# A change to a kernel

A Trainium2 kernel in raw Bass. Each change is traced through the code before it is run; then its result is given, and at the end why.

## The inputs

From the reference program:

~~~python
kernel_name = 'mk_sandwich_d1_jaxref_r8_98fb61'
~~~

The reference program's inputs, by name, type and shape:

~~~text
L0_attn_x: float32 [1, 2048, 128]
L0_attn_W_hg: float32 [256, 128]
L0_attn_W_out: float32 [128, 128]
L0_ffn_wqkv: float32 [2, 128, 1536]
L0_ffn_q_scale: float32 [2, 64]
L0_ffn_k_scale: float32 [2, 64]
L0_ffn_wo: float32 [2, 512, 128]
L0_ffn_ln_g: float32 [2, 128]
L0_ffn_ln_b: float32 [2, 128]
L0_ffn_w1: float32 [2, 128, 682]
L0_ffn_b1: float32 [2, 682]
L0_ffn_w2: float32 [2, 341, 128]
L0_ffn_b2: float32 [2, 128]
~~~

## The kernel

This version passes the check below. Parts that the changes do not touch are left out, as marked.

~~~python
from contextlib import ExitStack
import numpy as np
import concourse.bass as bass
from concourse import mybir
F32 = mybir.dt.float32
F32R = mybir.dt.float32r
BF16 = mybir.dt.bfloat16
I32 = mybir.dt.int32
ALU = mybir.AluOpType
ACT = mybir.ActivationFunctionType
AX = mybir.AxisListType
P = 128
DIM = 128
N = 2048
HEADS, DH, WINDOW = 8, 64, 64
INNER = HEADS * DH
PAIRS = HEADS // 2
HID = int(DIM * 4 * 2 / 3)
DEPTH = 2
TILES = N // P
GT = 4
GROUPS = TILES // GT
GTOK = GT * P
LAST = DEPTH * GROUPS
CHUNKS = [(0, 128), (128, 128), (256, HID - 256)]
TAIL = HID - 256
TABW = 4 * DH
MASKED = -1.0e30
LN_EPS = 1e-5
NORM_FLOOR = 1e-24
RSQRT_SEED = 0x5F3759DF
CHAIN = {0: 5, 1: 6}
def rotary_tables():
    half = np.arange(0, DH, 2, dtype=np.float32)
    inv = (np.float32(1.0) / np.power(np.float32(10000.0), half / np.float32(DH))).astype(np.float32)
    t = np.arange(N, dtype=np.float32)
    freqs = (t[:, None] * inv[None, :]).astype(np.float32).astype(np.float64)
    base = ((half + np.float32(0.4 * DH)) / np.float32(1.4 * DH)).astype(np.float32).astype(np.float64)
    power = (t.astype(np.float64) - N // 2) / float(WINDOW // 2)
    scale = base[None, :] ** power[:, None]
    cos, sin = np.cos(freqs), np.sin(freqs)
    both = lambda a, b: np.concatenate([a, b], axis=1)
# ... lines 43 to 45 left out
def constant_block():
    r, c = np.arange(P)[:, None], np.arange(P)[None, :]
    a = r % WINDOW
    band = (c >= a) & (c <= a + WINDOW)
    first = band & (c >= WINDOW)
    m = lambda ok: np.where(ok, 0.0, MASKED)
    return np.concatenate([np.eye(P), m(band), m(first)], axis=1).astype(np.float32)
def sandwich_kernel(nc, x, w_hg_t, w_out_t, wqkv, wo, ln_g, ln_b, w1, b1, w2, b2,
                    tables, head_scales, consts, out):
    ctx = ExitStack()
    with ctx:
        def sb(name, shape, dt=F32):
            return ctx.enter_context(nc.sbuf_tensor(name, shape, dt))
        def sem(name):
            return ctx.enter_context(nc.semaphore(name))
        group_in = nc.dram_tensor("group_in", (LAST, 1 + GTOK, DIM), F32, kind="Internal").ap()
        def tiles_of(ap):
            return ap.rearrange("(k p) d -> p k d", p=P)
        def group_tiles(ap, g):
            return ap[:, GT * g:GT * g + GT, :] if isinstance(g, int) else ap[:, bass.ds(GT * g, GT), :]
        def by_group(ap):
            return ap.rearrange("(g k p) d -> g p k d", k=GT, p=P)
# ... lines 68 to 76 left out
        wqkv_hi = [sb(f"wqkv_hi{l}", [P, 3 * INNER], F32R) for l in range(DEPTH)]
        w1_raw = [sb(f"w1_raw{l}", [P, 2 * HID]) for l in range(DEPTH)]
        w1_hi = [sb(f"w1_hi{l}", [P, 2 * HID], F32R) for l in range(DEPTH)]
        wqkv_lo = [sb(f"wqkv_lo{l}", [P, 3 * INNER], F32R) for l in range(DEPTH)]
        w1_lo = [sb(f"w1_lo{l}", [P, 2 * HID], F32R) for l in range(DEPTH)]
        wo_sb = [sb(f"wo_sb{l}", [P, 4, DIM]) for l in range(DEPTH)]
        w2_sb = [sb(f"w2_sb{l}", [P, 3, DIM]) for l in range(DEPTH)]
# ... lines 84 to 109 left out
        rot = [sb(f"rot{i}", [P, 2 * HEADS, DH]) for i in range(2)]
        q_t = sb("q_t", [P, PAIRS, P])
        k_t = sb("k_t", [P, PAIRS, WINDOW + GTOK])
        v_tok = [sb(f"v_tok{i}", [P, INNER]) for i in range(GT)]
        v_mid = [sb(f"v_mid{i}", [P, INNER]) for i in range(GT)]
# ... lines 115 to 117 left out
        probs = sb("probs", [P, HEADS, P])
        probs_t = sb("probs_t", [P, HEADS, P])
        o_tok = sb("o_tok", [P, INNER])
        o_t = sb("o_t", [P, 4, P])
# ... lines 122 to 124 left out
        h2_t = sb("h2_t", [P, GTOK])
        h2_hi, h2_lo = sb("h2_hi", [P, GTOK], F32R), sb("h2_lo", [P, GTOK], F32R)
        gelu_g = sb("gelu_g", [P, 3, GTOK])
        gated = sb("gated", [P, 3, GTOK])
# ... lines 129 to 133 left out
        bank = [ctx.enter_context(nc.psum_tensor(f"bank{i}", [P, 512], F32)) for i in range(4)]
        upper = ctx.enter_context(nc.psum_tensor("upper", [P, 4, 512], F32))
# ... lines 136 to 140 left out
        misc_bank = bank[7]
        pt_bank = s_bank
        o_bank = bank[2]
        up_bank = [(bank[3], bank[4]), (bank[0], bank[1]), (bank[7], bank[2])]
        ht_bank, h2t_bank = bank[3], bank[4]
        y_bank = bank[3]
# ... lines 147 to 174 left out
        s_done, max_ready, exp_done = sem("s_done"), sem("max_ready"), sem("exp_done")
        pt_done, pt_saved0, pt_saved1 = sem("pt_done"), sem("pt_saved0"), sem("pt_saved1")
        pv_done, o_ready, ot_done, ot_saved = sem("pv_done"), sem("o_ready"), sem("ot_done"), sem("ot_saved")
        wo_done, xa_ready = sem("wo_done"), sem("xa_ready")
        h2_in, carry_in, h2_ready = sem("h2_in"), sem("carry_in"), sem("h2_ready")
        h2t_done, h2t_saved, h2_split = sem("h2t_done"), sem("h2t_saved"), sem("h2_split")
        up_done, gelu_done, gated_done = sem("up_done"), sem("gelu_done"), sem("gated_done")
        down_done, y_read, y_ready = sem("down_done"), sem("y_read"), sem("y_ready")
        out_ready, stored = sem("out_ready"), sem("stored")
        FIRST_LAYER = 32 * GROUPS
# ... lines 185 to 188 left out
        def need(eng, s, value):
            if isinstance(value, int) and value <= 0:
                return
            eng.wait_ge(s, value)
            if eng.engine == mybir.EngineType.SP and not isinstance(value, int):
                settle(eng)
        def settle(eng):
            eng.sem_inc(settled[eng.engine.name], 1)
        class At:
            def __init__(self, G, j, back, layer):
                n = j + 3 - back
                self.t = GT * G + n
                self.slot, self.par, self.group = n % GT, n % 2, G + n // GT
                if isinstance(self.t, int):
                    self.valid = 0 <= self.t < DEPTH * TILES
                    self.layer = self.t // TILES
                    self.first = self.t % TILES == 0
                else:
                    self.valid, self.layer, self.first = True, layer, False
        def passes(eng, body, steps=None):
            body(-1, 0)
            body(0, 0)
# ... lines 211 to 223 left out
            def __init__(self, eng, s):
                self.eng, self.sem, self.base, self.n = eng, s, 0, 0
            def mark(self, ins):
                ins.then_inc(self.sem, 1)
                self.n += 1
            def catch_up(self):
                self.eng.wait_ge(self.sem, self.base + self.n)
            def link(self, ins):
                self.mark(ins)
                self.catch_up()
            def enter(self):
                self.start, self.n = self.base + self.n, 0
            def at(self, i, each):
                self.base, self.each = self.start + i * each, each
            def leave(self, times):
                assert self.n == self.each, f"a pass of the loop has {self.n} steps"
                self.base, self.n = self.start + times * self.each, 0
        def low_pieces(l):
            big = [(wqkv_lo[l], wqkv_raw[l], wqkv_hi[l], slice(n * INNER, (n + 1) * INNER)) for n in range(3)]
            return big + [(w1_lo[l], w1_raw[l], w1_hi[l], slice(n * HID, (n + 1) * HID)) for n in range(2)]
        PIECES = 5
        @block.sync
        def _(sp):
# ... lines 247 to 256 left out
            for l in range(DEPTH):
                sp.dma_start(wo_sb[l][:, :, :], wo[l].rearrange("(c p) d -> p c d", p=P)).then_inc(w_ffn_in, 16)
                sp.dma_start(w2_sb[l][:, 0:2, :], w2[l][0:256].rearrange("(c p) d -> p c d", p=P)).then_inc(w_ffn_in, 16)
                sp.dma_start(w2_sb[l][0:TAIL, 2, :], w2[l][256:HID]).then_inc(w_ffn_in, 16)
                sp.dma_start(w2_sb[l][TAIL:TAIL + 1, 2, :], b2[l:l + 1]).then_inc(w_ffn_in, 16)
                sp.dma_start(lngb[l][:, 0:1], ln_g[l].rearrange("(p a) -> p a", a=1)).then_inc(w_ffn_in, 16)
                sp.dma_start(lngb[l][:, 1:2], ln_b[l].rearrange("(p a) -> p a", a=1)).then_inc(w_ffn_in, 16)
                for part in range(2):
                    for c, (c0, cn) in enumerate(CHUNKS):
                        src = b1[l][part * HID + c0:part * HID + c0 + cn].rearrange("(p a) -> p a", a=1)
                        sp.dma_start(b1_sb[l][0:cn, 3 * part + c:3 * part + c + 1], src).then_inc(w_ffn_in, 16)
            sp.wait_ge(zeros_ready, 1)
            sp.dma_start(group_in[0, 0:1, :], zeros[0:1, :]).then_inc(zero_row, 16)
# ... lines 270 to 273 left out
            def load_group(G):
                need(sp, ht_done, G)
                sp.dma_start(h_tok[:, :, 0:64], tiles_of(group_in[G, 1:1 + GTOK, 0:64])).then_inc(h_in, 16)
                sp.dma_start(h_tok[:, :, 64:128], tiles_of(group_in[G, 0:GTOK, 64:128])).then_inc(h_in, 16)
            def load_tables(G):
                need(sp, tab_ready, GT * G)
                sp.dma_start(tab_raw[:, :, :], tables[G]).then_inc(tab_in, 16)
                sp.dma_start(head_scale[:, :], head_scales[G:G + 1].broadcast_to([P, TABW]) if isinstance(G, int)
                             else head_scales[bass.ds(G, 1), :].broadcast_to([P, TABW])).then_inc(tab_in, 16)
            def load_residual(G, j):
                need(sp, xa_ready, GT * (G - 1) + j + 1)
                sp.dma_start(x_res[:, j, :], group_in[G, 1 + j * P:1 + (j + 1) * P, :]).then_inc(res_in[j], 16)
            def load_h2(F):
                need(sp, xa_ready, GT * F + GT)
                need(sp, early_moved, F + 1)
                sp.dma_start(h2[0:1, :, 64:128], x_attn[P - 1:P, 0:GT, 64:128]).then_inc(h2_in, 16)
                sp.dma_start(h2[:, :, 0:64], x_attn[:, 1:GT + 1, 0:64]).then_inc(h2_in, 16)
                sp.dma_start(h2[1:113, :, 64:128], x_attn[0:112, 1:GT + 1, 64:128]).then_inc(h2_in, 16)
                sp.dma_start(h2[113:128, :, 64:128], x_attn[112:127, 1:GT + 1, 64:128]).then_inc(h2_in, 16)
            def load_carry(F):
                need(sp, h2_in, 64 * (F + 1))
                ends = isinstance(F, int) and F % GROUPS == GROUPS - 1
                last = zeros[P - 1:P, 64:128] if ends else x_attn[P - 1:P, GT, 64:128]
                sp.dma_start(x_attn[P - 1:P, 0, 64:128], last).then_inc(carry_in, 16)
            def store(F, layer):
                if layer == 0:
                    need(sp, y_ready, F + 1)
                    sp.dma_start(tiles_of(group_in[F + GROUPS, 1:1 + GTOK, :]), y[:, :, :]).then_inc(stored, 16)
                    if not (isinstance(F, int) and F == GROUPS - 1):
                        sp.dma_start(group_in[F + GROUPS + 1, 0:1, :], y[P - 1:P, GT - 1, :]).then_inc(stored, 16)
                else:
                    need(sp, out_ready, F - GROUPS + 1)
                    sp.dma_start(by_group(out)[F - GROUPS], y_out[:, :, :]).then_inc(stored, 16)
                need(sp, carry_in, 16 * (F + 1))
            def store_mixed(g):
                sp.dma_start(tiles_of(group_in[g, 1:1 + GTOK, :]), group_tiles(normed, g)).then_inc(xf_stored, 16)
                if not (isinstance(g, int) and g == GROUPS - 1):
                    src = normed[P - 1:P, GT * g + GT - 1, :]
                    sp.dma_start(group_in[g + 1, 0:1, :], src).then_inc(xf_stored, 16)
# ... lines 313 to 355 left out
        def _(pool):
# ... lines 357 to 365 left out
            def low_half(G):
                pool.wait_ge(w_high, 4)
                for lo, raw, hi, n in ((wqkv_lo[1], wqkv_raw[1], wqkv_hi[1], 3 * INNER // 2), (w1_lo[1], w1_raw[1], w1_hi[1], HID)):
                    cols = bass.ds(G * n - n, n)
                    pool.tensor_tensor(lo[:, cols], raw[:, cols], hi[:, cols].bitcast(F32), ALU.subtract).then_inc(w_split, 1)
            def add_mixed(g):
                if 0 < g < GROUPS - 1:
                    pool.wait_ge(mix_act, g)
                else:
                    pool.wait_ge(mix_done, 1 if g == 0 else 2)
                pool.tensor_tensor(group_tiles(x_in, g), group_tiles(x_in, g), group_tiles(normed, g), ALU.add).then_inc(x1_ready, 1)
            def scale_table(G, j):
                pool.wait_ge(tab_in, 32 * (G + 1))
                pool.tensor_tensor(tab[:, j, :], tab_raw[:, j, :], head_scale[:, :], ALU.mult).then_inc(tab_ready, 1)
# ... lines 380 to 383 left out
            def norm_roots(t):
                pool.wait_ge(ss_ready, t + 1)
                settle(pool)
                pool.tensor_scalar(floored[:, 0:2 * HEADS], ss[:, :], NORM_FLOOR, None, ALU.max).then_inc(ss_floored, 1)
                pool.wait_ge(ss_floored, t + 1)
                pool.tensor_tensor(rn[:, 0:2 * HEADS], floored[:, 0:2 * HEADS], minus_half[:, :], ALU.pow).then_inc(rn_ready, 1)
            def deviation_roots(n, variance_in, floored_in, done):
                pool.wait_ge(variance_in, n)
                pool.tensor_tensor(floored[:, 2 * HEADS:], mean_var[:, 0:GT, 1], eps[:, :], ALU.add).then_inc(floored_in, 1)
                pool.wait_ge(floored_in, n)
                pool.tensor_tensor(rn[:, 2 * HEADS:], floored[:, 2 * HEADS:], minus_half[:, 0:GT], ALU.pow).then_inc(done, 1)
            pool.wait_ge(init_done, 5)
            def body(G, layer):
                number = isinstance(G, int)
                for j in range(GT):
# ... lines 399 to 422 left out
                    if cur.valid and cur.slot == 0 and not (number and G < 0):
                        pool.wait_ge(k_saved, t)
                        pool.wait_ge(s_done, 2 * (t - GT + 1))
                        settle(pool)
                        if cur.first:
                            pool.memset(k_t[:, :, 0:WINDOW], 0.0).then_inc(k_carried, 1)
# ... lines 429 to 435 left out
        W_IN = 16 * DEPTH * 12
        @block.tensor
        def _(pe):
            def product3(out_ap, lhs, rhs, lhs_lo, rhs_lo, rhs_lo_ready=None):
                pe.matmul(out_ap, lhs, rhs, start=True, stop=False)
                pe.matmul(out_ap, lhs_lo, rhs, start=False, stop=False)
                if rhs_lo_ready:
                    pe.wait_ge(*rhs_lo_ready)
                return pe.matmul(out_ap, lhs, rhs_lo, start=False, stop=True)
            def mixer_transpose(g):
                need(pe, xn_ready, g + 1)
                for k in range(GT):
                    last = pe.transpose(qt_bank[:, k * P:(k + 1) * P], normed[:, GT * g + k, :], ident)
                last.then_inc(xnt_done, 1)
            def mixer_project(g):
                pe.wait_ge(xnt_hi, g + 1)
                need(pe, sig_done, 3 * g)
                need(pe, hidden_read, g)
                for n, b in enumerate((q_bank, k_bank)):
                    cols = slice(n * P, (n + 1) * P)
                    product3(b[:, :], w_hg_hi[:, cols], act_t_hi[:, :], w_hg_lo[:, cols], act_t_lo[:, :],
                             (xnt_lo, g + 1)).then_inc(hg_done, 1)
            def mixer_out(g):
                pe.wait_ge(scan_done, g + 1)
                for k in range(GT):
                    last = pe.matmul(mix_out[:, g, k * P:(k + 1) * P], scan_h[:, k * P:(k + 1) * P], w_out_sb[:, :],
                                     start=True, stop=True)
                last.then_inc(mixed, 1)
            pe.wait_ge(consts_in, 16)
# ... lines 465 to 474 left out
            pe.wait_ge(mix_done, 2)
            pe.wait_ge(mix_act, GROUPS - 2)
            def transpose_inputs(G):
                if isinstance(G, int) and G == 0:
                    pe.wait_ge(h_first_in, 16 * 5)
                else:
                    pe.wait_ge(h_in, 32 * G)
                for k in range(GT):
                    last = pe.transpose(ht_bank[:, k * P:(k + 1) * P], h_tok[:, k, :], ident)
                last.then_inc(ht_done, 1)
            def transpose_qk(a):
                pe.wait_ge(rot_scaled, a.t + 1)
                for half, (b, ready) in enumerate(((qt_bank, qt_done), (kt_bank, kt_done))):
                    for p in range(PAIRS):
                        h = half * HEADS + 2 * p
                        last = pe.transpose(b[:, p * P:(p + 1) * P], rot[a.par][:, h:h + 2, :].rearrange("p h d -> p (h d)"), ident)
                    last.then_inc(ready, 1)
            def transpose_o(a):
                pe.wait_ge(o_ready, a.t + 1)
                need(pe, xa_ready, a.t)
                for c in range(4):
                    last = pe.transpose(misc_bank[:, c * P:(c + 1) * P], o_tok[:, c * P:(c + 1) * P], ident)
                last.then_inc(ot_done, 1)
            def project_qkv(a):
                pe.wait_ge(ht_hi, a.group + 1)
                pe.wait_ge(ht_lo, a.group + 1)
                need(pe, q_rot, 2 * a.t)
                need(pe, k_rot, 2 * a.t)
                need(pe, squared, 2 * a.t)
                tok = slice(a.slot * P, (a.slot + 1) * P)
                for n, (b, ready) in enumerate(((q_bank, q_done), (k_bank, k_done), (v_bank, v_done))):
                    w = slice(n * INNER, (n + 1) * INNER)
                    if n == 2:
                        need(pe, v_saved, a.t)
                        need(pe, o_ready, a.t - 2)
                    product3(b[:, :], act_t_hi[:, tok], wqkv_hi[a.layer][:, w],
                             act_t_lo[:, tok], wqkv_lo[a.layer][:, w]).then_inc(ready, 1)
            def transpose_probs(a, half):
                pe.wait_ge(exp_done, 2 * a.t + 1 + half)
                for h in range(4 * half, 4 * half + 4):
                    last = pe.transpose(pt_bank[half][:, (h % 4) * P:(h % 4 + 1) * P], probs[:, h, :], ident)
                last.then_inc(pt_done, 1)
            def project_out(a):
                pe.wait_ge(ot_saved, a.t + 1)
                for c in range(4):
                    last = pe.matmul(misc_bank[:, 0:DIM], o_t[:, c, :], wo_sb[a.layer][:, c, :],
                                     start=(c == 0), stop=(c == 3))
                last.then_inc(wo_done, 1)
            def scores(a):
                if a.slot == 0:
                    pe.wait_ge(k_carried, a.group + 1)
                need(pe, pt_saved0, a.t)
                need(pe, pt_saved1, a.t)
                settle(pe)
                for low in (0, 64):
                    for half in range(2):
                        rows = slice(64 * half, 64 * half + 64)
                        pe.matmul(s_bank[half][low:low + 64, :], ident_bf[rows, rows],
                                  mask_bf[1 if a.first and low == 0 else 0][rows, :], start=True, stop=True)
                for p in range(PAIRS):
                    for low in (0, 64):
                        for half in range(2):
                            rows = slice(64 * half, 64 * half + 64)
                            at = a.slot * P + low
                            last = pe.matmul(s_bank[half][low:low + 64, p * P:(p + 1) * P], q_t[rows, p, low:low + 64],
                                             k_t[rows, p, at:at + P], start=False, stop=True, skip_group_check=True)
                            if p == PAIRS - 1 and low == 64:
                                last.then_inc(s_done, 1)
            def mix_values(a):
                pe.wait_ge(pt_saved0, a.t + 1)
                pe.wait_ge(pt_saved1, a.t + 1)
                pe.wait_ge(v_mid_in[a.slot], 32 * (a.group + 1))
                need(pe, o_ready, a.t)
                pe.wait_ge(v_saved, min(a.t + 3, DEPTH * TILES) if isinstance(a.t, int) else a.t + 3)
                for h in range(HEADS):
                    head = 2 * (h % PAIRS) + h // PAIRS
                    cols = slice(head * DH, (head + 1) * DH)
                    for low, v in ((0, v_mid[a.slot]), (64, v_tok[a.slot])):
                        last = pe.matmul(o_bank[low:low + 64, cols], probs_t[:, h, low:low + 64], v[:, cols],
                                         start=True, stop=True)
                last.then_inc(pv_done, 1)
            def transpose_h2(F):
                pe.wait_ge(h2_ready, F + 1)
                for k in range(GT):
                    last = pe.transpose(h2t_bank[:, k * P:(k + 1) * P], h2[:, k, :], ident)
                last.then_inc(h2t_done, 1)
            def feed_forward(F, layer, t_now):
                taken = min(t_now, DEPTH * TILES) if isinstance(F, int) else t_now
                pe.wait_ge(h2t_saved, 2 * F + 1)
                for c, (c0, cn) in enumerate(CHUNKS):
                    if c == 1:
                        pe.wait_ge(q_rot, 2 * taken)
                        pe.wait_ge(k_rot, 2 * taken)
                        pe.wait_ge(squared, 2 * taken)
                    if c == 2:
                        pe.wait_ge(ot_saved, min(t_now - 3, DEPTH * TILES) if isinstance(F, int) else t_now - 3)
                        pe.wait_ge(xa_ready, min(t_now - 4, DEPTH * TILES) if isinstance(F, int) else t_now - 4)
                        pe.wait_ge(o_ready, min(t_now - 2, DEPTH * TILES) if isinstance(F, int) else t_now - 2)
                    for part, b in enumerate(up_bank[c]):
                        w = slice(part * HID + c0, part * HID + c0 + cn)
                        last = product3(b[0:cn, :], w1_hi[layer][:, w], h2_hi[:, :], w1_lo[layer][:, w], h2_lo[:, :],
                                        (h2_split, F + 1) if c == 0 and part == 0 else None)
                    last.then_inc(up_done, 1)
                for c, (c0, cn) in enumerate(CHUNKS):
                    pe.wait_ge(gated_done, 3 * F + c + 1)
                    for k in range(GT):
                        rows = cn + 1 if c == 2 else cn
                        last = pe.matmul(y_bank[:, k * P:(k + 1) * P], gated[0:rows, c, k * P:(k + 1) * P],
                                         w2_sb[layer][0:rows, c, :], start=(c == 0 and k == 0), stop=(c == 2),
                                         skip_group_check=True)
                last.then_inc(down_done, 1)
            pe.wait_ge(init_done, 5)
            pe.wait_ge(const_bf, 3)
            pe.wait_ge(w_ffn_in, W_IN)
            pe.wait_ge(low_split, PIECES)
            transpose_inputs(0)
            def body(G, layer):
                number = isinstance(G, int)
                if number and G == GROUPS - 1:
                    pe.wait_ge(w_high, 2 * DEPTH)
                    pe.wait_ge(w_split, 4)
                for j in range(GT):
                    cur, prev, mid, done, after = (At(G, j, back, layer) for back in range(5))
                    ffn = j == 2 and not (number and G < 1)
                    if cur.valid:
                        project_qkv(cur)
                    if after.valid:
                        project_out(after)
                    if mid.valid:
                        transpose_probs(mid, 0)
                        transpose_probs(mid, 1)
                    if prev.valid:
                        if j == 3:
                            pe.wait_ge(y_read, G + 1)
                        transpose_qk(prev)
                    if done.valid:
                        transpose_o(done)
                    if mid.valid:
                        mix_values(mid)
                    if prev.valid:
                        pe.wait_ge(q_saved, prev.t + 1)
                        pe.wait_ge(k_saved, prev.t + 1)
                    if j == 0 and not (number and not 0 <= G < LAST - 1):
                        transpose_inputs(G + 1)
                    if ffn:
                        transpose_h2(G - 1)
                    if prev.valid:
                        scores(prev)
                    if ffn:
                        feed_forward(G - 1, (G - 1) // GROUPS if number else layer, cur.t + 1 if not number
                                     else min(cur.t + 1, DEPTH * TILES + 4))
            passes(pe, body)
        @block.scalar
        def _(act):
            act.wait_ge(w_mix_in, 32)
            act.copy(w_hg_hi[:, :], w_hg_raw[:, :]).then_inc(w_mix_high, 1)
            def high_parts(l):
                act.wait_ge(w_big_in[l], 32)
                act.copy(wqkv_hi[l][:, :], wqkv_raw[l][:, :]).then_inc(w_high, 1)
                act.copy(w1_hi[l][:, :], w1_raw[l][:, :]).then_inc(w_high, 1)
            def mixer(g):
                act.wait_ge(xnt_done, g + 1)
                need(act, hg_done, 2 * g)
                act.copy(act_t_hi[:, :], qt_bank[:, :]).then_inc(xnt_hi, 1)
                act.wait_ge(hg_done, 2 * g + 2)
                need(act, scan_done, g)
                act.activation(sig_hidden[:, :], q_bank[:, :], ACT.Sigmoid).then_inc(sig_done, 1)
                act.activation(sig_gate[:, :], k_bank[:, :], ACT.Sigmoid).then_inc(sig_done, 1)
                act.activation(coef_a[:, :], k_bank[:, :], ACT.Sigmoid, scale=-1.0).then_inc(sig_done, 1)
            def constants():
                act.wait_ge(consts_in, 16)
                act.copy(ident_bf[:, :], ident).then_inc(const_bf, 1)
                for n, m in enumerate(mask_bf):
                    src = const[:, (n + 1) * P:(n + 2) * P]
                    act.copy(m[:, :].rearrange("p (h k) -> p h k", h=GT),
                             src.unsqueeze(1).broadcast_to([P, GT, P])).then_inc(const_bf, 1)
            mixer(0)
            high_parts(0)
            mixer(1)
            constants()
            mixer(2)
            high_parts(1)
            mixer(3)
            act.wait_ge(w_ffn_in, W_IN)
            def group_normalise(g, src):
                for k in range(GT):
                    t = GT * g + k
                    last = act.activation(normed[:, t, :], src(k), ACT.Identity, bias=shift[:, t:t + 1], scale=rn[:, t:t + 1])
                return last
            act.wait_ge(shift_ready, 1)
            for g in range(1, GROUPS - 1):
                group_normalise(g, lambda k: mix_out[:, g, k * P:(k + 1) * P]).then_inc(mix_act, 1)
            def save_inputs(G):
                act.wait_ge(ht_done, G + 1)
                need(act, v_done, GT * G)
                act.copy(act_t_hi[:, :], ht_bank[:, :]).then_inc(ht_hi, 1)
            save_inputs(0)
            act.wait_ge(shift_ready, 2)
            for g in range(1, GROUPS):
                group_normalise(g, lambda k: x_in[:, GT * g + k, :]).then_inc(xf_ready, 1)
            def exponentials(a, half):
                act.wait_ge(max_ready, 2 * a.t + 1 + half)
                if half == 0:
                    need(act, pt_done, 2 * a.t)
                    need(act, o_ready, a.t - 1)
                for h in range(4 * half, 4 * half + 4):
                    last = act.activation(probs[:, h, :], s_bank[half][:, (h % 4) * P:(h % 4 + 1) * P], ACT.Exp,
                                          bias=neg_max[a.par][:, h:h + 1], accum_out=row_sum[a.par][:, h:h + 1])
                last.then_inc(exp_done, 1)
            def body(G, layer):
                number = isinstance(G, int)
                for j in range(GT):
                    cur, prev, mid, done = (At(G, j, back, layer) for back in range(4))
                    if mid.valid:
                        exponentials(mid, 0)
                        exponentials(mid, 1)
                    if cur.valid:
                        act.wait_ge(v_done, cur.t + 1)
                        need(act, pv_done, cur.t - 3)
                        if not (number and cur.t < GT):
                            moved = At(G, j, 3, layer)
                            act.wait_ge(v_mid_in[moved.slot], 32 * (moved.group + 1))
                        act.copy(v_tok[cur.slot][:, :], v_bank[:, :]).then_inc(v_saved, 1)
                        need(act, ss_ready, cur.t)
                        for n, (b, read) in enumerate(((q_bank, q_rot), (k_bank, k_rot))):
                            act.wait_ge(read, 2 * (cur.t + 1))
                            act.activation(sq[:, n * INNER:(n + 1) * INNER], b[:, :], ACT.Square).then_inc(squared, 1)
                    if mid.valid:
                        act.wait_ge(pt_done, 2 * mid.t + 1)
                        need(act, pv_done, mid.t)
                        act.copy(probs_t[:, 0:4, :], pt_bank[0][:, :].rearrange("p (h t) -> p h t", h=4)).then_inc(pt_saved0, 1)
                        if j == 1:
                            act.wait_ge(pt_done, 2 * mid.t + 2)
                            act.copy(probs_t[:, 4:8, :], pt_bank[1][:, :].rearrange("p (h t) -> p h t", h=4)).then_inc(pt_saved1, 1)
                    if prev.valid:
                        act.wait_ge(qt_done, prev.t + 1)
                        need(act, s_done, 2 * prev.t)
                        act.copy(q_t[:, :, :], qt_bank[:, :].rearrange("p (c t) -> p c t", c=PAIRS)).then_inc(q_saved, 1)
                        act.wait_ge(kt_done, prev.t + 1)
                        if prev.slot == GT - 1:
                            act.wait_ge(k_carried, prev.group + 1)
                        act.copy(k_t[:, :, WINDOW + prev.slot * P:WINDOW + (prev.slot + 1) * P],
                                 kt_bank[:, :].rearrange("p (c t) -> p c t", c=PAIRS)).then_inc(k_saved, 1)
                    if done.valid:
                        act.wait_ge(ot_done, done.t + 1)
                        need(act, wo_done, done.t)
                        act.copy(o_t[:, :, :], misc_bank[:, :].rearrange("p (c t) -> p c t", c=4)).then_inc(ot_saved, 1)
                    if j == 0 and not (number and not 0 <= G < LAST - 1):
                        save_inputs(G + 1)
                    if j == 2 and not (number and G < 1):
                        F = G - 1
                        l = F // GROUPS if number else layer
                        act.wait_ge(h2t_done, F + 1)
                        for dst in (h2_hi, h2_t):
                            act.activation(dst[:, :], h2t_bank[:, :], ACT.Identity, bias=lngb[l][:, 1:2],
                                           scale=lngb[l][:, 0:1]).then_inc(h2t_saved, 1)
                        for c, (c0, cn) in enumerate(CHUNKS):
                            act.wait_ge(up_done, 3 * F + c + 1)
                            act.activation(gelu_g[0:cn, c, :], up_bank[c][1][0:cn, :], ACT.Gelu,
                                           bias=b1_sb[l][0:cn, 3 + c:4 + c]).then_inc(gelu_done, 1)
            passes(act, body)
        @block.vector
        def _(dve):
            steps = Steps(dve, dve_chain)
            link = steps.link
            def newton_seed(cols):
                steps.catch_up()
                steps.mark(dve.tensor_scalar(rn[:, cols].bitcast(I32), nw_x[:, cols].bitcast(I32), -0.5,
                                               float(RSQRT_SEED - 2 ** 30 - 2 ** 22), ALU.mult, ALU.add))
            def cubic_round(cols):
                steps.catch_up()
                link(dve.tensor_tensor(nw_t[:, cols], rn[:, cols], rn[:, cols], ALU.mult))
                link(dve.tensor_tensor(nw_t[:, cols], nw_t[:, cols], nw_x[:, cols], ALU.mult))
                link(dve.scalar_tensor_tensor(nw_t[:, cols], nw_t[:, cols], 5 / 3, nw_t[:, cols], ALU.add, ALU.mult))
                steps.mark(dve.scalar_tensor_tensor(rn[:, cols], nw_t[:, cols], 1.25, rn[:, cols], ALU.add, ALU.mult))
            def newton_square(cols):
                steps.catch_up()
                steps.mark(dve.scalar_tensor_tensor(nw_t[:, cols], rn[:, cols], 27 / 8, rn[:, cols], ALU.mult, ALU.mult))
            def newton_product(cols):
                steps.catch_up()
                steps.mark(dve.tensor_tensor(nw_t[:, cols], nw_t[:, cols], nw_x[:, cols], ALU.mult))
            def newton_update(cols):
                steps.catch_up()
                return dve.scalar_tensor_tensor(rn[:, cols], nw_t[:, cols], 9 / 4, rn[:, cols], ALU.add, ALU.mult)
            def newton_round(cols):
                newton_square(cols)
                newton_product(cols)
                return newton_update(cols)
            def group_stats(g, src):
                for k in range(GT):
                    last = dve.bn_stats(stats[:, GT * g + k, :], src(k))
                return last
            def inverse_deviations(g0, g1):
                cols = slice(GT * g0, GT * g1)
                for t in range(GT * g0, GT * g1):
                    last = dve.bn_aggr(mean_var[:, t, :], stats[:, t, :])
                link(last)
                steps.mark(dve.tensor_scalar(nw_x[:, cols], mean_var[:, cols, 1], LN_EPS, -0.5, ALU.add, ALU.mult))
                newton_seed(cols)
                cubic_round(cols)
                steps.mark(newton_round(cols))
                steps.catch_up()
            def group_shift(g0, g1):
                cols = slice(GT * g0, GT * g1)
                dve.scalar_tensor_tensor(shift[:, cols], mean_var[:, cols, 0], -1.0, rn[:, cols],
                                         ALU.mult, ALU.mult).then_inc(shift_ready, 1)
            def group_normalise(g, src, at=None):
                for k in range(GT):
                    t = GT * (g if at is None else at) + k
                    last = dve.tensor_scalar(normed[:, GT * g + k, :], src(k), mean_var[:, t, 0:1], rn[:, t:t + 1],
                                             ALU.subtract, ALU.mult)
                return last
            def mixer_split(g):
                dve.wait_ge(xnt_hi, g + 1)
                dve.tensor_tensor(act_t_lo[:, :], qt_bank[:, :], act_t_hi[:, :].bitcast(F32), ALU.subtract).then_inc(xnt_lo, 1)
            def low_part(n):
                if n == 0:
                    dve.wait_ge(w_high, 1)
                if n == 3:
                    dve.wait_ge(w_high, 2)
                lo, raw, hi, cols = low_pieces(0)[n]
                dve.tensor_tensor(lo[:, cols], raw[:, cols], hi[:, cols].bitcast(F32), ALU.subtract).then_inc(low_split, 1)
            def mixer_values(g):
                dve.wait_ge(sig_done, 3 * g + 3)
                link(dve.tensor_scalar(sig_hidden[:, :], sig_hidden[:, :], 0.5, None, ALU.min))
                dve.scalar_tensor_tensor(value_b[:, :], q_bank[:, :], 0.0, sig_hidden[:, :], ALU.max, ALU.add).then_inc(hidden_read, 1)
            def mixer_scan(g, carry):
                dve.wait_ge(hidden_read, g + 1)
                link(dve.tensor_tensor(value_b[:, :], value_b[:, :], sig_gate[:, :], ALU.mult))
                need(dve, mixed, g)
                dve.tensor_tensor_scan(scan_h[:, :], coef_a[:, :], value_b[:, :], scan_carry[:, 0:1] if carry else 0.0,
                                       ALU.mult, ALU.add).then_inc(scan_done, 1)
                dve.wait_ge(scan_done, g + 1)
                dve.tensor_copy(scan_carry[:, :], scan_h[:, GTOK - 1:GTOK])
# ... lines 809 to 823 left out
            for g in range(2, GROUPS):
                group_normalise(g, tile_of(g)).then_inc(xn_ready, 1)
            mixer_scan(0, False)
            for g in range(1, GROUPS):
                for n in {1: (0, 1), 2: (2,), 3: (3, 4)}[g]:
                    low_part(n)
                mixer_values(g)
                if g + 1 < GROUPS:
                    mixer_split(g + 1)
                mixer_scan(g, True)
                last = group_stats(g - 1, out_of(g - 1))
            link(last)
# ... lines 836 to 852 left out
            def split_inputs(G):
                dve.wait_ge(ht_hi, G + 1)
                need(dve, v_done, GT * G)
                dve.tensor_tensor(act_t_lo[:, :], ht_bank[:, :], act_t_hi[:, :].bitcast(F32), ALU.subtract).then_inc(ht_lo, 1)
            split_inputs(0)
            def rotate(a):
                dve.wait_ge(tab_ready, a.t + 1)
                need(dve, rot_added, 2 * a.t)
                for n, (b, ready, done) in enumerate(((q_bank, q_done, q_rot), (k_bank, k_done, k_rot))):
                    dve.wait_ge(ready, a.t + 1)
                    src = b[:, :].rearrange("p (h d) -> p h d", h=HEADS)
                    for m, dst in enumerate((rot_cos, rot_sin)):
                        table = tab[:, a.slot, (2 * n + m) * DH:(2 * n + m + 1) * DH]
                        dve.tensor_tensor(dst[:, n * HEADS:(n + 1) * HEADS, :], src,
                                          table.unsqueeze(1).broadcast_to([P, HEADS, DH]), ALU.mult).then_inc(done, 1)
            def sum_squares(a):
                dve.wait_ge(squared, 2 * (a.t + 1))
                need(dve, ss_floored, a.t)
                dve.tensor_reduce(ss[:, :], sq[:, :].rearrange("p (h d) -> p h d", h=2 * HEADS), AX.X, ALU.add).then_inc(ss_ready, 1)
            def variances(src, done):
                settle(dve)
                for k in range(GT):
                    last = dve.bn_stats(stats[:, k, :], src[:, k, :])
                link(last)
                settle(dve)
                for k in range(GT):
                    last = dve.bn_aggr(mean_var[:, k, :], stats[:, k, :])
                last.then_inc(done, 1)
            def normalise_tiles(dst, src, ready, n):
                dve.wait_ge(ready, n)
                for k in range(GT):
                    col = 2 * HEADS + k
                    last = dve.tensor_scalar(dst[:, k, :], src[:, k, :], mean_var[:, k, 0:1], rn[:, col:col + 1],
                                             ALU.subtract, ALU.mult)
                return last
            def save_probs(a):
                dve.wait_ge(pt_done, 2 * a.t + 2)
                need(dve, pv_done, a.t)
                dve.tensor_copy(probs_t[:, 4:8, :], pt_bank[1][:, :].rearrange("p (h t) -> p h t", h=4)).then_inc(pt_saved1, 1)
            def add_residual(a):
                dve.wait_ge(wo_done, a.t + 1)
                if isinstance(a.t, int) and a.t < GT:
                    dve.wait_ge(x_res_first, 16)
                else:
                    dve.wait_ge(res_in[a.slot], 16 * a.group)
                dst = x_early[:, a.slot, :] if a.slot < 2 else x_attn[:, a.slot + 1, :]
                dve.tensor_tensor(dst, misc_bank[:, 0:DIM], x_res[:, a.slot, :], ALU.add).then_inc(xa_ready, 1)
            def row_max(a, half):
                dve.wait_ge(s_done, 2 * a.t + 1 + half)
                need(dve, exp_done, 2 * (a.t - 1))
                src = s_bank[half][:, :].rearrange("p (h k) -> p h k", h=4)
                dve.tensor_reduce(neg_max[a.par][:, 4 * half:4 * half + 4], src, AX.X, ALU.max, negate=True).then_inc(max_ready, 1)
            def invert_sums(a):
                dve.wait_ge(exp_done, 2 * a.t + 2)
                steps.mark(dve.reciprocal(inv_sum[:, :], row_sum[a.par][:, :]))
            def divide_o(a):
                steps.catch_up()
                dve.wait_ge(pv_done, a.t + 1)
                need(dve, ot_done, a.t)
                split = lambda ap: ap.rearrange("p (c f d) -> p f c d", f=2, d=DH)
                inverse = inv_sum[:, :].rearrange("p (f c) -> p f c", f=2).unsqueeze(3).broadcast_to([P, 2, PAIRS, DH])
                dve.tensor_tensor(split(o_tok[:, :]), split(o_bank[:, :]), inverse, ALU.mult).then_inc(o_ready, 1)
            def split_h2(F):
                dve.wait_ge(h2t_saved, 2 * (F + 1))
                dve.tensor_tensor(h2_lo[:, :], h2_t[:, :], h2_hi[:, :].bitcast(F32), ALU.subtract).then_inc(h2_split, 1)
            def gate(F, layer, c, cn):
                dve.wait_ge(gelu_done, 3 * F + c + 1)
                dve.scalar_tensor_tensor(gated[0:cn, c, :], up_bank[c][0][0:cn, :], b1_sb[layer][0:cn, c:c + 1],
                                         gelu_g[0:cn, c, :], ALU.add, ALU.mult).then_inc(gated_done, 1)
            def place_early(G):
                if not (isinstance(G, int) and G >= LAST):
                    dve.wait_ge(xa_ready, GT * G + 2)
                    dve.tensor_copy(x_attn[:, 1:3, :], x_early[:, :, :]).then_inc(early_moved, 1)
            def finish_group(F, layer):
                dve.wait_ge(down_done, F + 1)
                dve.wait_ge(stored, 16 + 32 * F if layer == 0 else FIRST_LAYER)
                add = dve.tensor_tensor(y[:, :, :], y_bank[:, :].rearrange("p (k d) -> p k d", k=GT),
                                        x_attn[:, 1:GT + 1, :], ALU.add)
                add.then_inc(y_read, 1)
                dve.wait_ge(y_read, F + 2)
                dve.wait_ge(carry_in, 16 * (F + 1))
                place_early(F + 1)
                if layer == 0:
                    dve.nop().then_inc(y_ready, 1)
            def body(G, layer):
                number = isinstance(G, int)
                for j in range(GT):
                    cur, prev, mid, done, after = (At(G, j, back, layer) for back in range(5))
                    norm, ffn = (j == n and not (number and G < 1) for n in (1, 2))
                    final = j == 3 and (GROUPS < G != LAST - 1 if number else layer == DEPTH - 1)
                    if mid.valid and j != 3:
                        row_max(mid, 0)
                    if done.valid and j != 3:
                        invert_sums(done)
                    if done.valid and j != 3:
                        divide_o(done)
                    if mid.valid and j != 3:
                        row_max(mid, 1)
                    if cur.valid:
                        rotate(cur)
                    if after.valid:
                        add_residual(after)
                    if j == 0 and number and G == LAST:
                        variances(y, y_var)
                        dve.wait_ge(stored, FIRST_LAYER + 16 * (LAST - 2 - GROUPS))
                        normalise_tiles(y_out, y, y_dev, LAST - 1 - GROUPS).then_inc(y_normed, 1)
                    if mid.valid and j != 1:
                        save_probs(mid)
                    if ffn:
                        normalise_tiles(h2, h2, h2_dev, G).then_inc(h2_ready, 1)
                    if cur.valid:
                        sum_squares(cur)
                    if norm:
                        dve.wait_ge(h2_in, 64 * G)
                        variances(h2, h2_var)
                    if final:
                        variances(y, y_var)
                        need(dve, stored, FIRST_LAYER + 16 * (G - 1 - GROUPS))
                        normalise_tiles(y_out, y, y_dev, G - GROUPS).then_inc(y_normed, 1)
                    if j == 0 and not (number and not 0 <= G < LAST - 1):
                        split_inputs(G + 1)
                    if ffn:
                        split_h2(G - 1)
                    if j == 2:
                        if mid.valid:
                            invert_sums(mid)
                            divide_o(mid)
                        for half in range(2):
                            if prev.valid:
                                row_max(prev, half)
                    if ffn:
                        l = (G - 1) // GROUPS if number else layer
                        for c, (c0, cn) in enumerate(CHUNKS):
                            gate(G - 1, l, c, cn)
                        finish_group(G - 1, l)
                    elif j == 2 and number and G == 0:
                        dve.nop().then_inc(y_read, 1)
                        place_early(0)
            passes(dve, body, steps)
def kernel(L0_attn_x, L0_attn_W_hg, L0_attn_W_out, L0_ffn_wqkv, L0_ffn_q_scale, L0_ffn_k_scale, L0_ffn_wo,
           L0_ffn_ln_g, L0_ffn_ln_b, L0_ffn_w1, L0_ffn_b1, L0_ffn_w2, L0_ffn_b2):
    import concourse.bacc as bacc
    from concourse.bass_utils import run_bass_kernel_spmd
    tables = np.tile(rotary_tables().reshape(GROUPS, GT, P, TABW).transpose(0, 2, 1, 3), (DEPTH, 1, 1, 1))
    q_s, k_s = np.asarray(L0_ffn_q_scale), np.asarray(L0_ffn_k_scale)
    head_scales = np.repeat(np.concatenate([q_s, q_s, k_s, k_s], axis=1), GROUPS, axis=0)
    arrays = {
        "x": np.asarray(L0_attn_x).reshape(N, DIM),
        "w_hg_t": np.asarray(L0_attn_W_hg).T,
        "w_out_t": np.asarray(L0_attn_W_out).T,
        "wqkv": L0_ffn_wqkv, "wo": L0_ffn_wo,
        "ln_g": L0_ffn_ln_g, "ln_b": L0_ffn_ln_b, "w1": L0_ffn_w1, "b1": L0_ffn_b1, "w2": L0_ffn_w2,
        "b2": L0_ffn_b2, "tables": tables, "head_scales": head_scales, "consts": constant_block(),
    }
    arrays = {k: np.ascontiguousarray(v) for k, v in arrays.items()}
    nc = bacc.Bacc("TRN2", target_bir_lowering=False, num_devices=1)
    args = [nc.dram_tensor(k, a.shape, mybir.dt.from_np(a.dtype), kind="ExternalInput").ap() for k, a in arrays.items()]
    out = nc.dram_tensor("out", (N, DIM), F32, kind="ExternalOutput").ap()
    sandwich_kernel(nc, *args, out)
    r = run_bass_kernel_spmd(nc, [arrays], core_ids=[0])
    return r.results[0]["out"].reshape(1, N, DIM)
~~~

## The check

Each version is built for the chip and then run in the instruction-level simulator with its race detector on. The run must end, and the outputs must be finite and agree with the reference within bounds. A version can fail by a data race, a semaphore race, a deadlock, NaN or inf, wrong values, a read of memory that it has not written, or a refusal by the build. The simulator fills memory that was never written with NaN and refuses most reads of bytes that still belong to an earlier tile.

## Change 1, to the kernel above

~~~diff
--- before.py
+++ after.py
@@ -542,11 +542,13 @@
                                 last.then_inc(s_done, 1)
             def mix_values(a):
                 pe.wait_ge(pt_saved0, a.t + 1)
-                pe.wait_ge(pt_saved1, a.t + 1)
                 pe.wait_ge(v_mid_in[a.slot], 32 * (a.group + 1))
                 need(pe, o_ready, a.t)
                 pe.wait_ge(v_saved, min(a.t + 3, DEPTH * TILES) if isinstance(a.t, int) else a.t + 3)
                 for h in range(HEADS):
+                    if h == PAIRS:
+                        pe.wait_ge(pt_saved1, a.t + 1)
+                        settle(pe)
                     head = 2 * (h % PAIRS) + h // PAIRS
                     cols = slice(head * DH, (head + 1) * DH)
                     for low, v in ((0, v_mid[a.slot]), (64, v_tok[a.slot])):
@@ -570,10 +572,15 @@
                         pe.wait_ge(ot_saved, min(t_now - 3, DEPTH * TILES) if isinstance(F, int) else t_now - 3)
                         pe.wait_ge(xa_ready, min(t_now - 4, DEPTH * TILES) if isinstance(F, int) else t_now - 4)
                         pe.wait_ge(o_ready, min(t_now - 2, DEPTH * TILES) if isinstance(F, int) else t_now - 2)
-                    for part, b in enumerate(up_bank[c]):
-                        w = slice(part * HID + c0, part * HID + c0 + cn)
-                        last = product3(b[0:cn, :], w1_hi[layer][:, w], h2_hi[:, :], w1_lo[layer][:, w], h2_lo[:, :],
-                                        (h2_split, F + 1) if c == 0 and part == 0 else None)
+                    cols = [slice(part * HID + c0, part * HID + c0 + cn) for part in range(2)]
+                    for b, w in zip(up_bank[c], cols):
+                        pe.matmul(b[0:cn, :], w1_hi[layer][:, w], h2_hi[:, :], start=True, stop=False)
+                        pe.matmul(b[0:cn, :], w1_lo[layer][:, w], h2_hi[:, :], start=False, stop=False)
+                    if c == 0:
+                        pe.wait_ge(h2_split, F + 1)
+                        settle(pe)
+                    for b, w in zip(up_bank[c], cols):
+                        last = pe.matmul(b[0:cn, :], w1_hi[layer][:, w], h2_lo[:, :], start=False, stop=True)
                     last.then_inc(up_done, 1)
                 for c, (c0, cn) in enumerate(CHUNKS):
                     pe.wait_ge(gated_done, 3 * F + c + 1)
@@ -703,9 +710,6 @@
                         act.wait_ge(pt_done, 2 * mid.t + 1)
                         need(act, pv_done, mid.t)
                         act.copy(probs_t[:, 0:4, :], pt_bank[0][:, :].rearrange("p (h t) -> p h t", h=4)).then_inc(pt_saved0, 1)
-                        if j == 1:
-                            act.wait_ge(pt_done, 2 * mid.t + 2)
-                            act.copy(probs_t[:, 4:8, :], pt_bank[1][:, :].rearrange("p (h t) -> p h t", h=4)).then_inc(pt_saved1, 1)
                     if prev.valid:
                         act.wait_ge(qt_done, prev.t + 1)
                         need(act, s_done, 2 * prev.t)
@@ -956,7 +960,7 @@
                         variances(y, y_var)
                         dve.wait_ge(stored, FIRST_LAYER + 16 * (LAST - 2 - GROUPS))
                         normalise_tiles(y_out, y, y_dev, LAST - 1 - GROUPS).then_inc(y_normed, 1)
-                    if mid.valid and j != 1:
+                    if mid.valid:
                         save_probs(mid)
                     if ffn:
                         normalise_tiles(h2, h2, h2_dev, G).then_inc(h2_ready, 1)
~~~

### Trace

1. The diff, hunk by hunk.
 - `mix_values`: `pt_saved1 >= a.t + 1` moves from before the head loop to `h == PAIRS` (4), and a `settle(pe)` follows it. It touches `probs_t`, `o_bank` = `bank[2]`, `v_mid` and `v_tok`.
 - `feed_forward`: the per-part `product3` is split. Both parts issue their two `h2_hi` matmuls first. Then, for c == 0, comes the wait `h2_split >= F + 1` with a `settle`, and last the two `h2_lo` matmuls. It touches `up_bank[c]`, which is (3,4), (0,1), (7,2).
 - ScalarE body: the `j == 1` copy of `pt_bank[1]` into `probs_t[:, 4:8, :]`, its `pt_done` wait and its `pt_saved1` increment are removed.
 - VectorE body: `save_probs(mid)` now also runs at j == 1.

2. Counting `pt_saved1`. Before, VectorE incremented it at j = 0, 2, 3 and ScalarE at j = 1. After, VectorE increments it once for every valid `mid`. For G = 0, mid is At(0, j, 2), so n = j + 1 and t = 1..4 for j = 0..3. The pass G = -1 at j = 3 has t = 0. That gives one increment per tile, the value after tile t is t + 1, and all increments come from one engine. The waits `pt_saved1 >= a.t + 1` in `mix_values` and `need(pe, pt_saved1, a.t)` in `scores` still match.

3. Does the moved copy deadlock at j = 1? VectorE runs `row_max(mid,0)`, `invert_sums(done)`, `divide_o(done)`, `row_max(mid,1)`, `rotate(cur)`, `add_residual(after)`, `save_probs(mid)`.
 - `save_probs` waits for `pt_done >= 2t + 2`. TensorE supplies this in `transpose_probs(mid, 1)`, after `exp_done` = 2t + 2, and ScalarE computes that from the two `row_max` results, which are earlier on VectorE.
 - `transpose_probs` follows `project_qkv(cur)` and `project_out(after)`, whose needs come from earlier steps.
 - `sum_squares(cur)` follows `save_probs` and waits for `squared`. ScalarE gives that before its own `pt_done` wait.
 No cycle forms. The printed j = 0 order has the same shape.

4. Is `probs_t[:, 4:8, :]` overwritten too early at j = 1? `save_probs` has `need(dve, pv_done, a.t)`, so every `mix_values` matmul of tile t - 1 has ended. `s_bank[1]` is not overwritten by `scores` until `need(pe, pt_saved1, a.t)`. The waits that the removed ScalarE block had (`pt_done` 2t + 2, `pv_done` t) both stand in `save_probs`. ScalarE's next `exponentials` write `probs`, whose readers are covered by `need(act, pt_done, 2 * a.t)`. That line closes the suspicion.

5. `mix_values` with the late wait. Heads 0..3 read `probs_t[:, 0..3, :]`, covered by `pt_saved0 >= t + 1`. Heads 4..7 read the other half after `pt_saved1 >= t + 1`. Could the earlier writes to `bank[2]` meet a reader? The previous tile's `divide_o` is closed by `need(pe, o_ready, a.t)`. The gate that reads `up_bank[2][1]` = `bank[2]` as gelu input on ScalarE is followed by `gated_done`, which the same TensorE queue waited for in the down projection. `save_probs` reads `pt_bank[1]`, an alias of `s_bank[1]` and not of `o_bank`. The exact bank number of `s_bank` is in left-out lines. Each matmul is a whole group of its own, so the bit clearing of `start=True` loses no partial sum.

6. `feed_forward` and accumulation flags. With the parts interleaved, two groups are open at once, but in different banks: 3 and 4, then 0 and 1, then 7 and 2. The Trainium skill's PSUM page says that a first matmul clears the bits of its own 2 KiB bank only, so neither group spoils the other. The sum of three terms per bank is the same, in the same order. The values as such are intact.

7. Which waits guarded the first write to each bank for c == 0? The names are `ht_bank, h2t_bank = bank[3], bank[4]` and `up_bank[0]` = `(bank[3], bank[4])`. So part 1 writes the very bank that holds the transposed h2. ScalarE reads that bank twice:
 `for dst in (h2_hi, h2_t): act.activation(dst[:, :], h2t_bank[:, :], ...).then_inc(h2t_saved, 1)`.
 The first read brings `h2t_saved` to 2F + 1 and the second to 2F + 2.

8. The old order. Part 0 issued two matmuls into bank 3, then waited `h2_split >= F + 1` inside `product3`. `split_h2(F)` on VectorE increments that only after `h2t_saved >= 2 * (F + 1)`, that is, after the second ScalarE read. Part 1's first write to bank 4 came behind that wait in the TensorE queue. So the `h2_split` wait also protected `h2t_bank`.

9. The new order at the first trip, G = 1, j = 2, F = 0:
 - TensorE `wait_ge(h2t_saved, 1)` passes when `h2_hi` is written;
 - two matmuls go into bank 3;
 - `pe.matmul(bank[4][0:128, :], w1_hi[0][:, 256-col part...], h2_hi, start=True)` goes into bank 4;
 - only afterwards comes `h2_split >= 1`.
 The label in the third item is loose: for part 1, c0 = 0, w is slice(HID, HID + 128) with HID = 341, so columns 341..468. The bank is unaffected by this correction.
 Meanwhile ScalarE issues the activation into `h2_t`, reading all 512 columns and 128 partitions of bank 4. It may start only about when `h2t_saved` becomes 1.

10. Does another wait order that write behind the second read? Between `transpose_h2(F)` and the bank 4 matmul, TensorE executes `scores(prev)` and the `h2t_saved >= 2F + 1` wait.
 - `scores` waits on `k_carried`, `pt_saved0` and `pt_saved1` for earlier tiles. ScalarE's and VectorE's contributions there precede the h2 activations.
 - `q_saved` and `k_saved` are likewise before them on ScalarE.
 - The `q_rot`, `k_rot`, `squared` waits are under c == 1, and those of c == 2 are later still.
 Nothing requires `h2t_saved >= 2F + 2`. Two 512-column matmuls into bank 3 are no ordering either.

11. The consequence. TensorE writes and ScalarE reads the same bytes, bank and quadrants, unordered. The PSUM page says that such a pair on one bank and quadrant is a collision, and the overwrite could also replace h2 before `h2_t` is taken. It repeats in the middle trips (for example F = 3, where `h2t_saved` 7 is awaited and 8 is needed) and at the last, F = 7.

12. Other banks. Bank 3 for c == 0 has no second reader of h2. For c == 1 and c == 2 all waits come before both parts, so the interleave opens nothing there. The last matmul's `up_done` increment still covers both banks, since matmuls complete in program order.

13. Weighing. The move of `save_probs` and the split wait in `mix_values` close by their own waits. The early start of part 1 on `bank[4]`, against the `h2_t` activation, has no ordering on any schedule, and the race detector should meet it at F = 0. Left-out parts of `passes` and `body` do not bear on it. The forecast is a data race on the PSUM bank shared by `h2t_bank` and `up_bank[0][1]`.

Verdict before the run: it fails with a data race (chance of passing: 3 in 100).

### Result

The version failed with a data race.

~~~text
PsumBankConflict: PSUM bank conflict (core 0): PE WRITE(upper) and the earlier Activation READ(upper) both use PSUM bank 4, partitions 0-31, and nothing orders them: the earlier instruction is Activation instruction #176 and engine PE is only synchronized with Activation instructions through #175.
Prior Instruction I-4316 : ACT Activation out=[dt.float32@h2_t_set:[[512, 128], [1, 512]]] in=[dt.float32@upper_set:[[2048, 128], [1, 512]], dt.float32@lngb0_set+1:[[2, 128], [1, 1]], dt.float32@lngb0_set:[[2, 128], [1, 1]], 0] func=ActivationFunctionType.Identity  update:S[h2t_saved]++1
Current Instruction I-2096 :  PE Matmult out=[dt.float32@upper_set:[[2048, 128], [1, 512]]] in=[dt.float32r@h2_hi_set:[[512, 128], [1, 512]], dt.float32r@w1_hi0_set+341:[[682, 128], [1, 128]]] start_tensor_calc=True stop_tensor_calc=False tile_size=(128, 128) tile_position=(0, 0) 
~~~

## Trying a fix

Steps 9 to 11 found this: Activation #176 is the `h2_t` read of `h2t_bank` (bank 4), while PE, synchronized through #175, overwrites it from `w1_hi0` column 341. A repair needs `h2t_saved >= 2 * F + 2` before part 1's first matmul only, so part 0 keeps its early start.

~~~diff
--- before.py
+++ after.py
@@ -574,5 +574,8 @@
                         pe.wait_ge(o_ready, min(t_now - 2, DEPTH * TILES) if isinstance(F, int) else t_now - 2)
                     cols = [slice(part * HID + c0, part * HID + c0 + cn) for part in range(2)]
-                    for b, w in zip(up_bank[c], cols):
+                    for part, (b, w) in enumerate(zip(up_bank[c], cols)):
+                        if c == 0 and part == 1:
+                            pe.wait_ge(h2t_saved, 2 * F + 2)
+                            settle(pe)
                         pe.matmul(b[0:cn, :], w1_hi[layer][:, w], h2_hi[:, :], start=True, stop=False)
                         pe.matmul(b[0:cn, :], w1_lo[layer][:, w], h2_hi[:, :], start=False, stop=False)
~~~

The second `h2t_saved` increment comes from the `h2_t` activation itself, so the bank 4 write then follows its read. That activation needs nothing later from TensorE, so no deadlock arises. Both `h2_hi` pairs still precede the `h2_split` wait. The added wait and `settle` cost one more loop value and counter increment, whose limits rest on left-out lines; a hidden fault elsewhere in the change remains a small risk. Chance of passing: 87 in 100.

The patched version passed the check.

The run confirms that the wait `h2t_saved >= 2 * F + 2` cures the fault under the check; the patched version was not run on a chip. It gives up only the overlap of part 1's two `h2_hi` matmuls with the `h2_t` activation. Both parts may still start before `h2_split`. The limits that the forecast feared rest on left-out lines. No run tested the `mix_values` and `save_probs` hunks alone.

## Why change 1 failed

By the message and the Trainium skill's PSUM page, accesses by two engines to one bank and quadrant must be ordered. Before the change, `h2_split` in part 0's `product3` held part 1's write behind both reads. `settle(pe)` is not what orders the pair now. A run on a chip could go wrong: overlapping accesses can raise an error or read wrong data, and the transposed `h2` in `bank[4]` could be overwritten before `h2_t` is taken (not run).

The trace in hindsight. The forecast was right. Steps 7 to 10 decided it: the shared `bank[4]`, the two reads, and the lost cover of `h2_split`.

Step 4 is false in a detail: "The waits that the removed ScalarE block had (`pt_done` 2t + 2, `pv_done` t)". The removed lines held only the `pt_done` wait; `need(act, pv_done, mid.t)` stands before the first copy and remains.

Step 3 is false where it says that the needs of `project_qkv(cur)` come from earlier steps: at j = 1 its `need(pe, o_ready, a.t - 2)` is met by `divide_o(done)` of the same step. That call stands before `save_probs` on VectorE, so there is still no cycle.

Step 5 mislabels the reader of `up_bank[2][1]`: it is the Gelu activation on ScalarE, while `gate` on VectorE reads `up_bank[2][0]`; the order through `gated_done` holds. The patched version keeps the `save_probs` move and the late `pt_saved1` wait, and the check found no fault in it.

To carry over. When matmuls move ahead of a semaphore wait, list every bank they write and check whether that wait, through its producer, was also what held the write behind another engine's last access to the bank, read or write.
